# A change to a kernel

A Trainium2 kernel in raw Bass for eight cores. Each change is traced through the code before it is run; then its result is given, and at the end why.

## The inputs

From the reference program:

~~~python
kernel_name = 'mk_decoder_preln_d1_seqx_r8_63e151'
~~~

The reference program's inputs, by name, type and shape, before any split over the cores:

~~~text
x: float32 [4, 256, 256]
itok_BxS_13_99985: int32 [4, 256]
ctx_2048: float32 [4, 256, 256]
L0_attn_Wq: float32 [256, 512]
L0_attn_Wk: float32 [256, 128]
L0_attn_Wv: float32 [256, 128]
L0_attn_Wo: float32 [512, 256]
L0_attn_lambda_q1: float32 [16]
L0_attn_lambda_k1: float32 [16]
L0_attn_lambda_q2: float32 [16]
L0_attn_lambda_k2: float32 [16]
L0_attn_gn_w: float32 [512]
L0_attn_gn_b: float32 [512]
L0_ffn_router_w: float32 [8, 256]
L0_ffn_gate_w: float32 [8, 256, 176]
L0_ffn_up_w: float32 [8, 256, 176]
L0_ffn_down_w: float32 [8, 176, 256]
L0_ffn_s_gate_w: float32 [256, 352]
L0_ffn_s_gate_b: float32 [352]
L0_ffn_s_up_w: float32 [256, 352]
L0_ffn_s_up_b: float32 [352]
L0_ffn_s_down_w: float32 [352, 256]
L0_ffn_s_down_b: float32 [256]
~~~

## The kernel

This version passes the check below. Parts that the changes do not touch are left out, as marked.

~~~python
from contextlib import ExitStack
import numpy as np
import concourse.bass as bass
from concourse import mybir
F32 = mybir.dt.float32
F32R = mybir.dt.float32r
BF16 = mybir.dt.bfloat16
I32 = mybir.dt.int32
U32 = mybir.dt.uint32
ALU = mybir.AluOpType
ACT = mybir.ActivationFunctionType
AX_X = mybir.AxisListType.X
NCORES = 8
P = 128
NB, T, D = 4, 256, 256
NT, ND = T // P, D // P
H, KV, DH = 16, 4, 16
REP = H // KV
VW = 2 * DH
QC, KC = H * VW, KV * VW
NG = KV
NU = 2 * NG
LAMBDA_INIT = 0.2
EPS = 1e-5
E1, VOCAB = 4, 12500
E2, INNER = 8, 176
SI = 2 * INNER
HID = E2 * INNER + SI
NCH = (HID + P - 1) // P
LAST = HID - (NCH - 1) * P
MASKED = -1.0e30
C_COS, C_SIN = 0, NT * DH
C_IOTA = C_SIN + NT * DH
C_OWN0, C_OWN1 = C_IOTA + E2, C_IOTA + E2 + 1
C_EPS, C_HALF, C_PLUS_HALF = C_OWN1 + 1, C_OWN1 + 2, C_OWN1 + 3
C_SIGN = C_PLUS_HALF + 1
NCONST = C_SIGN + 2
S_GNW, S_GNB, S_LAM, NSMALL = 0, NG, 2 * NG, 2 * NG + 4 * DH
QA = REP * VW
QB = QC - QA
HGROUPS = [(11, 3), (0, 4), (4, 4), (8, 3)]
NSPLIT = len(HGROUPS) - 1
def build(nc, a, out):
    ctx = ExitStack()
    with ctx:
        def sb(name, shape, dt=F32):
            return ctx.enter_context(nc.sbuf_tensor(name, shape, dt))
        def sem(name):
            return ctx.enter_context(nc.semaphore(name))
# ... lines 50 to 52 left out
        with ExitStack() as raw:
            sgu, gu, dn = (raw.enter_context(nc.sbuf_tensor(name, shape, F32)) for name, shape in shapes)
        sgu_lo, gu_lo, dn_lo = (sb(name + "_lo", shape, F32R) for name, shape in shapes)
        sgu_hi = sb("sgu_hi", shapes[0][1], F32R)
        bias_in, bias = sb("bias_in", [3, 2, 2 * SI]), sb("bias", [1, D])
        const = sb("const", [P, NCONST])
        small = sb("small", [P, NSMALL])
        ident, blk = sb("ident", [P, P]), sb("blk", [P, P])
        ident_r = sb("ident_r", [P, P], F32R)
# ... lines 62 to 74 left out
        own_part = sb("own_part", [P, NG, NT, P])
        own = sb("own", [P, NG, P])
        y = sb("y", [P, NG, P])
        gstat, gmv = sb("gstat", [P, NG, 6]), sb("gmv", [P, NG, 2])
        gtmp = sb("gtmp", [P, 4, NG])
        x_own = sb("x_own", [P, D + 1])
        tok = sb("tok", [P, P], I32)
        reached, routed, half_routed = sb("reached", [P, E1 - 1, P]), sb("routed", [P, E1, P]), sb("half_routed", [P, E1, P])
        xb = sb("xb", [P, 2, D + 1])
# ... lines 84 to 95 left out
        with ExitStack() as lead_in:
            def sb_l(name, shape, dt=F32):
                return lead_in.enter_context(nc.sbuf_tensor(name, shape, dt))
            x_in, xt, wqkv = sb_l("x_in", [P, NT, D]), sb_l("xt", [P, ND, T]), sb_l("wqkv", [P, ND * (QC + 2 * KC)])
            w_at = tuple(ND * n for n in (0, KC, KC + QA, KC + QC, QC + 2 * KC))
            w_k, w_qa, w_qb, w_v = (wqkv[:, a0:a1].rearrange("p (c n) -> p c n", c=ND) for a0, a1 in zip(w_at, w_at[1:]))
            table, rope, qk = sb_l("table", [P, 2, NT, KC]), sb_l("rope", [P, 2, NT, QC + KC]), sb_l("qk", [P, NT, QC + KC])
        gu_hi = sb("gu_hi", shapes[1][1], F32R)
        with ExitStack() as attention:
            def sb_a(name, shape, dt=F32):
                return attention.enter_context(nc.sbuf_tensor(name, shape, dt))
            sums_t, inv_t = sb_a("sums_t", [P, 2 * T]), sb_a("inv_t", [P, 2 * T])
            parts_n = sb_a("parts_n", [P, 2, T])
            qt, kt = sb_a("qt", [P, H, T], F32R), sb_a("kt", [P, 2, KV, T], F32R)
            stack_q = sb_a("stack_q", [P, NT, H, 2, 4, DH], F32R)
            stack_k = sb_a("stack_k", [P, NT, KV, 2, 4, DH], F32R)
            probs_0, probs_1 = sb_a("probs_0", [P, 2, REP, 2, T]), sb_a("probs_1", [P, 2, REP, 2, P])
            v, v_second = sb_a("v", [P, NT, KC]), sb_a("v_second", [P, NT, KC])
        n_whole = HGROUPS[NSPLIT][1]
        dn_hi = sb("dn_hi", [P, NCH - n_whole, D], F32R)
        gate_t, gate_a, hid = sb("gate_t", [P, HID]), sb("gate_a", [P, HID]), sb("hid", [P, HID])
        ht, ht_whole = sb("ht", [P, 2, NCH - n_whole, P], F32R), sb("ht_whole", [P, n_whole, P])
        xm = gate_t[:, 0:ND * E1 * P].rearrange("p (c e t) -> p c e t", c=ND, e=E1)
        hm = gate_a[:, 0:ND * E1 * P].rearrange("p (c e t) -> p c e t", c=ND, e=E1)
        z_tanh, zh = (hid[:, k * D:(k + 1) * D] for k in range(2))
        bank = ctx.enter_context(nc.psum_tensor("bank", [P, 8, 512], F32))
        s_x, s_const, s_wk, s_wq, s_wv, s_small, s_own, s_tok = (
            sem("s_" + n) for n in ("x", "const", "wk", "wq", "wv", "small", "own", "tok"))
        s_wo, s_ctx, s_sgu, s_gu, s_dn, s_bias, s_out = (
            sem("s_" + n) for n in ("wo", "ctx", "sgu", "gu", "dn", "bias", "out"))
        f_ready, i_zero, i_ready, blk_ready, z_ready, c_ready = (
            sem(n) for n in ("f_ready", "i_zero", "i_ready", "blk_ready", "z_ready", "c_ready"))
        lam_sum, lam_exp, lam_ready, gn_ready = (sem(n) for n in ("lam_sum", "lam_exp", "lam_ready", "gn_ready"))
        a_aggr, a_var, a_rstd, a_xc, a_xt_mm, a_xt0, a_xt1 = (
            sem("a_" + n) for n in ("aggr", "var", "rstd", "xc", "xt_mm", "xt0", "xt1"))
        a_table, a_proj, a_v_mm, a_v, a_mul, a_rot, a_rot_b, a_hi, a_lo = (
            sem("a_" + n) for n in ("table", "proj", "v_mm", "v", "mul", "rot", "rot_b", "hi", "lo"))
        a_tk, a_kt0, a_kt1, a_qt1 = (sem("a_" + n) for n in ("tk", "kt0", "kt1", "qt1"))
        a_s, a_max, a_hi_m, a_shift = sem("a_s"), sem("a_max"), sem("a_hi_m"), sem("a_shift")
        a_tr, a_taken, a_kept = sem("a_tr"), sem("a_taken"), sem("a_kept")
        a_sum, a_pv, a_pv_read, a_inv = (
            sem("a_" + n) for n in ("sum", "pv", "pv_read", "inv"))
        a_ao, a_ao_last = sem("a_ao"), sem("a_ao_last")
        t_reached, t_routed = sem("t_reached"), sem("t_routed")
        (g_part, g_half, g_own, g_agg, g_off, g_dev, g_mm, g_eps, g_var, g_cen, g_y, g_y_last,
         g_wo, g_mean) = (
            sem("g_" + n) for n in ("part", "half", "own", "agg", "off", "dev", "mm", "eps", "var", "cen",
                                    "y", "y_last", "wo", "mean"))
        b_x, b_aggr, b_var, b_rstd, b_std, b_xc, b_tr, b_xm, b_xt, b_z, b_act, b_h, b_htr, b_hm, b_y = (
            sem("b_" + n) for n in ("x", "aggr", "var", "rstd", "std", "xc", "tr", "xm", "xt", "z", "act", "h", "htr", "hm",
                                    "y"))
        b_str, b_row, b_up, b_neg, b_re, b_tanh, b_hid, b_ctr, b_ct, b_down, b_out = (
            sem("b_" + n) for n in ("str", "row", "up", "neg", "re", "tanh", "hid", "ctr", "ct", "down", "out"))
        w_hi, w_lo, b_xl, b_cl, b_route, b_shared, b_bias_hi, b_bias, w_sum, w_mean, w_mean_ct = (
            sem(n) for n in ("w_hi", "w_lo", "b_xl", "b_cl", "b_route", "b_shared", "b_bias_hi", "b_bias", "w_sum", "w_mean", "w_mean_ct"))
        dve_done, pool_done = sem("dve_done"), sem("pool_done")
        S_RING, B_RING, SUM_BANK, O_BANK = (0, 1, 2), (3, 4, 5), 6, 7
        inv = bank[:, SUM_BANK, 0:2 * NU]
        XT_BANK, K_BANK, QA_BANK, QB_BANK, V_BANK, KT_BANK = (0, 1), 2, 3, (6, 7), 6, (1, 2)
        DEV_BANK, G_BANK, WO_BANK, WARM_BANK = (0, 4), (1, 3), 0, 2
        XM_BANK, Z_BANK, HM_BANK, Y_BANK, XN_BANK, STD_BANK = (4, 7), (5, 6), (4, 7), 3, (5, 0), 1
        SG_BANK, SU_BANK, EX_BANK, HT_BANK, DN_BANK = 5, 4, (6, 0, 1, 2, 4, 5, 6, 0), (3, 1, 2, 3), 7
        RT_BANK = 3
        top_e, gap, share, weight, first = (bank[:, RT_BANK, 384 + 8 * k:384 + 8 * (k + 1)] for k in range(5))
        ROUTER, SHARED_UP = slice(0, E2), slice(E2, E2 + SI)
        def columns(n):
            return slice(E2 * INNER, HID) if n == 0 else slice((n - 1) * INNER, n * INNER)
        S_USES = 6
        def score_bank(g, i):
            return bank[:, S_RING[(S_USES * g + i) % len(S_RING)], :]
        TR_0, S_00, TR_1, S_01, S_11, QUERY = 0, 1, 3, 4, 6, 8
        FIRST_USES = {TR_0: 2, S_00: 4, S_00 + 1: 5}
        QUERY_USES = ((0, 1), (3, 6))
        QUERIES_DVE = (1, 6, 13, 23)
        def ring_use(g, i):
            if g == 0 and i in FIRST_USES:
                return FIRST_USES[i]
            return 4 + 10 * min(g, 2) + 8 * max(g - 2, 0) + i
        def query_use(g, t):
            return QUERY_USES[g][t] if g < 2 else ring_use(g - 2, QUERY + t)
        def ring_bank(k):
            return bank[:, B_RING[k % len(B_RING)], :]
        def taken(k):
            if k in QUERIES_DVE:
                return a_qt1, QUERIES_DVE.index(k) + 1
            return a_taken, k + 1 - sum(q < k for q in QUERIES_DVE)
        BLOCKS = ((S_00, 0, 0), (S_01, 0, 1), (S_11, 1, 1))
        def prob(g, s, t, l):
            if s == 1:
                return probs_1[:, g % 2, :, l, :]
            return probs_0[:, g % 2, :, l, t * P:(t + 1) * P]
        def parts(j, t):
            if j == 0:
                dst, src, places = stack_k[:, t, :, :, :, :], qk[:, t, QC:], (slice(0, 2), 2)
            else:
                hs, cols = (slice(0, REP), slice(0, QA)) if j == 1 else (slice(REP, H), slice(QA, QC))
                dst, src, places = stack_q[:, t, hs, :, :, :], qk[:, t, cols], (slice(0, 4, 2), 1)
            dst = dst.rearrange("p g l v d -> p (g l) v d")
            return src.rearrange("p (m d) -> p m d", d=DH), dst[:, :, places[0], :], dst[:, :, places[1], :]
        W_SHARED, W_EXPERT, W_DOWN = 0, ND, ND + E2
        def piece(i):
            if i < W_EXPERT:
                return sgu[:, i, :], sgu_hi[:, i, :], sgu_lo[:, i, :]
            if i < W_DOWN:
                e = i - W_EXPERT
                return gu[:, e, :, :], gu_hi[:, e, :, :], gu_lo[:, e, :, :]
            c0, n = HGROUPS[i - W_DOWN]
            o = slice(at(i - W_DOWN), at(i - W_DOWN) + n)
            return dn[:, c0:c0 + n, :], dn_hi[:, o, :], dn_lo[:, c0:c0 + n, :]
        def at(j):
            return sum(n for _, n in HGROUPS[:j])
        def low_piece(engine, i):
            w, hi, lo = piece(i)
            return engine.tensor_tensor(lo, w, hi.bitcast(F32), ALU.subtract)
        HALVES = (slice(0, NG - 1), slice(NG - 1, NG))
        ON_POOL = NG - 2
        def summed_halves(g):
            return (a_ao, g + 1) if g < ON_POOL else (a_ao_last, g - ON_POOL + 1)
        block = ctx.enter_context(nc.Block())
        @block.sync
        def _(sp):
            sp.dma_start(x_in[:, :, :], a["x"]).then_inc(s_x, 16)
            sp.dma_start(const[:, :], a["consts"]).then_inc(s_const, 16)
            sp.dma_start(wqkv[:, w_at[2]:w_at[3]], a["wqkv"][:, w_at[2]:w_at[3]]).then_inc(s_wq, 16)
            sp.dma_start(wqkv[:, w_at[3]:], a["wqkv"][:, w_at[3]:]).then_inc(s_wv, 16)
            sp.dma_start(x_own[:, 0:D], a["x_own"]).then_inc(s_own, 16)
            sp.dma_start(tok[:, :], a["tok"]).then_inc(s_tok, 16)
            sp.dma_start(wo[:, :, 0:D], a["wo"]).then_inc(s_wo, 16)
            sp.dma_start(sgu[:, :, :], a["sgu"]).then_inc(s_sgu, 16)
            sp.dma_start(bias_in[:, :, :], a["bias_in"]).then_inc(s_bias, 16)
            sp.dma_start(bias[:, :], a["bias"]).then_inc(s_bias, 16)
            sp.dma_start(ct[:, :, :, 0:D], a["ctx"]).then_inc(s_ctx, 16)
            for e in range(0, E2, 2):
                sp.dma_start(gu[:, e:e + 2, :, :], a["gu"][:, e:e + 2, :, :]).then_inc(s_gu, 16)
            rows = a["dn"][0:(NCH - 1) * P, :].rearrange("(c p) d -> p c d", p=P)
            sp.dma_start(dn[:, 0:NCH - 1, :], rows).then_inc(s_dn, 16)
            sp.dma_start(dn[0:LAST, NCH - 1, :], a["dn"][(NCH - 1) * P:, :]).then_inc(s_dn, 16)
            sp.wait_ge(b_out, 1)
            sp.dma_start(out, result[:, :]).then_inc(s_out, 16)
            sp.wait_ge(s_out, 16)
        @block.gpsimd
        def _(pool):
            eps, minus_half = const[:, C_EPS:C_EPS + 1], const[:, C_HALF:C_HALF + 1]
            pool.memset(ident[:, :], 0.0).then_inc(i_zero, 1)
            pool.wait_ge(i_zero, 1)
# ... lines 241 to 249 left out
            ins.then_inc(z_ready, 1)
            pool.wait_ge(s_const, 16)
            pool.wait_ge(a_aggr, NT)
            pool.tensor_tensor(var_a[:, :], mv_a[:, :, 1], eps.to_broadcast([P, NT]), ALU.add).then_inc(a_var, 1)
# ... lines 254 to 257 left out
            for k, c0 in enumerate((C_COS, C_SIN)):
                pool.tensor_tensor(
                    table[:, k, :, :].rearrange("p t (m d) -> p t m d", d=DH),
                    const[:, c0:c0 + NT * DH].rearrange("p (t d) -> p t d", t=NT).unsqueeze(2).to_broadcast(
                        [P, NT, KC // DH, DH]),
                    rstd_a[:, :].unsqueeze(2).unsqueeze(3).to_broadcast([P, NT, KC // DH, DH]), ALU.mult
                    ).then_inc(a_table, 1)
            for l in range(2):
                pool.memset(kt[:, l, :, :].bitcast(F32), 0.0).then_inc(z_ready, 1)
            pool.wait_ge(s_small, 16)
            pool.tensor_scalar(gn[:, :, :], small[:, 0:2 * NG].rearrange("p (k g) -> p k g", k=2),
                               1.0 - LAMBDA_INIT, None, ALU.mult).then_inc(gn_ready, 1)
            pool.wait_ge(blk_ready, 1)
            pool.tensor_tensor(centre[:, :], ident[:, :], blk[:, :], ALU.subtract).then_inc(gn_ready, 1)
            def routes():
                pool.wait_ge(s_tok, 16)
                for e in range(1, E1):
                    pool.tensor_scalar(reached[:, e - 1, :], tok[:, :], float(e * (VOCAB // E1)), None, ALU.is_ge
                                       ).then_inc(t_reached, 1)
                pool.tensor_scalar(routed[:, E1 - 1, :], tok[:, :], float((E1 - 1) * (VOCAB // E1)), None, ALU.is_ge
                                   ).then_inc(t_reached, 1)
                pool.tensor_scalar(routed[:, 0, :], tok[:, :], float(VOCAB // E1), None, ALU.is_lt).then_inc(t_reached, 1)
                pool.wait_ge(t_reached, E1 + 1)
                pool.tensor_tensor(routed[:, 1:E1 - 1, :], reached[:, 0:E1 - 2, :], reached[:, 1:, :], ALU.subtract
                                   ).then_inc(t_routed, 1)
                pool.wait_ge(t_routed, 1)
                pool.tensor_tensor(half_routed[:, :, :].rearrange("p e t -> p (e t)"), routed[:, :, :].rearrange("p e t -> p (e t)"),
                                   const[:, C_PLUS_HALF:C_PLUS_HALF + 1].to_broadcast([P, E1 * P]), ALU.mult
                                   ).then_inc(t_routed, 1)
            routes()
            for t in range(NT):
                pool.wait_ge(a_mul, t + 1)
                pool.tensor_tensor(qk[:, t, QA:QC], rope[:, 0, t, QA:QC], rope[:, 1, t, QA:QC], ALU.add
                                   ).then_inc(a_rot_b, 1)
            def shift(g, t):
                pool.wait_ge(a_max, S_USES * g + (2 if t == 0 else S_USES))
                heads = slice(REP * g, REP * (g + 1))
                high, rest = (stack_q[:, t, heads, :, 3, k] for k in range(2))
                pool.tensor_scalar(high, nmax[:, g % 2, t, :, :], 1.0, None, ALU.mult).then_inc(a_hi_m, 1)
                pool.wait_ge(a_hi_m, NT * g + t + 1)
                pool.tensor_tensor(rest, nmax[:, g % 2, t, :, :], high.bitcast(F32), ALU.subtract).then_inc(a_shift, 1)
            def attended(g):
                pool.wait_ge(a_pv_read, g + 1)
                pool.tensor_tensor(ao[:, g, :], parts_n[:, 0, :], parts_n[:, 1, :], ALU.add).then_inc(a_ao, 1)
            def own_tokens(g):
                pool.wait_ge(*summed_halves(g))
                for t, col in ((0, C_OWN0), (1, C_OWN1)):
                    pool.tensor_tensor(own_part[:, g, t, :], ao[:, g, t * P:(t + 1) * P],
                                       const[:, col:col + 1].to_broadcast([P, P]), ALU.mult).then_inc(g_part, 1)
                pool.wait_ge(g_part, 2 * g + 2)
                pool.tensor_tensor(own[:, g, :], own_part[:, g, 0, :], own_part[:, g, 1, :], ALU.add).then_inc(g_own, 1)
            def low(i):
                pool.wait_ge(w_hi, i + 1)
                low_piece(pool, i).then_inc(w_lo, 1)
            def past(g, i):
                first, s, t = BLOCKS[i]
                for l in range(2):
                    pool.wait_ge(*taken(ring_use(g, first + l)))
                    block = prob(g, s, t, l)
                    pool.affine_select(block, block, [[0, REP], [1, P]], ALU.is_ge, 0.0, base=0, channel_multiplier=-1
                                       ).then_inc(a_kept, 1)
            shift(0, 0)
            shift(0, 1)
            for g in range(NG):
# ... lines 322 to 324 left out
                if g == 0:
                    pool.wait_ge(a_v, 1)
                    pool.wait_ge(lam_ready, 1)
                    pool.tensor_tensor(v_second[:, :, :].rearrange("p t c -> p (t c)"),
                                       v[:, :, :].rearrange("p t c -> p (t c)"),
                                       lam[:, 5:6].to_broadcast([P, NT * KC]), ALU.mult).then_inc(a_v, 1)
                for i in ((0,), (1,), (2,), ())[g]:
                    low(i)
# ... lines 333 to 351 left out
            for k in range(2):
# ... lines 353 to 357 left out
                if k == 1:
                    pool.tensor_tensor(std[:, :], var_b[:, k:k + 1], rstd_b[:, k:k + 1], ALU.mult).then_inc(b_std, 1)
                    pool.wait_ge(b_std, 1)
                    pool.tensor_tensor(std_parts[:, 0:2], std[:, :].to_broadcast([P, 2]), const[:, C_SIGN:C_SIGN + 2],
                                       ALU.mult).then_inc(b_std, 1)
                    pool.wait_ge(b_std, 2)
                    pool.tensor_tensor(std_parts[:, 2:3], std[:, :], std_parts[:, 0:1].bitcast(F32), ALU.subtract
                                       ).then_inc(b_std, 1)
                pool.tensor_scalar(half_b[:, k:k + 1], rstd_b[:, k:k + 1], 0.5, None, ALU.mult).then_inc(pool_done, 1)
                pool.wait_ge(pool_done, 2 * k + 1)
                pool.tensor_tensor(half_sq[:, k:k + 1], half_b[:, k:k + 1], rstd_b[:, k:k + 1], ALU.mult
                                   ).then_inc(pool_done, 1)
                if k == 1:
                    pool.wait_ge(pool_done, 2 * k + 2)
                    pool.tensor_scalar(quarter_sq[:, :], half_sq[:, 1:2], 0.5, None, ALU.mult).then_inc(pool_done, 1)
                for i in (range(6, W_DOWN), range(W_DOWN, W_DOWN + NSPLIT))[k]:
                    low(i)
        @block.scalar
        def _(act):
            act.dma_start(wqkv[:, 0:w_at[2]], a["wqkv"][:, 0:w_at[2]]).then_inc(s_wk, 16)
            act.dma_start(small[:, :], a["small"]).then_inc(s_small, 16)
            act.preload_act_table(ACT.Exp)
            act.wait_ge(a_xt_mm, 1)
            act.activation(xt[:, :, 0:P], bank[:, XT_BANK[0], 0:D].rearrange("p (c t) -> p c t", c=ND), ACT.Copy
                           ).then_inc(a_xt0, 1)
            act.wait_ge(lam_sum, 1)
            act.activation(lam[:, 2:4], lam[:, 0:2], ACT.Exp).then_inc(lam_exp, 1)
            def high(j):
                act.wait_ge(a_rot if j < 2 else a_rot_b, j % 2 + 1)
                for t in range(NT) if j < 2 else (j - 2,):
                    src, hi, lo = parts(min(j, 2), t)
                    n = src.shape[1]
                    ins = act.activation(hi, src.unsqueeze(2).to_broadcast([P, n, 2, DH]), ACT.Copy)
                ins.then_inc(a_hi, 1)
            def keys(t):
                act.wait_ge(a_tk, t + 1)
                act.wait_ge(z_ready, 3)
                for l in range(t, 2):
                    r = slice(64 * l, 64 * l + 64)
                    ins = act.activation(kt[r, l, :, t * P:(t + 1) * P],
                                         bank[r, KT_BANK[t], :].rearrange("p (g s) -> p g s", g=KV), ACT.Copy)
                ins.then_inc(a_kt0, 1)
            def queries(g, k):
                act.wait_ge(a_tr, k + 1)
                act.activation(qt[:, REP * g:REP * (g + 1), 0:P], ring_bank(k).rearrange("p (h s) -> p h s", h=REP), ACT.Copy
                               ).then_inc(a_taken, 1)
            def values():
                act.wait_ge(a_v_mm, 1)
                act.wait_ge(a_rstd, 1)
                for t in range(NT):
                    ins = act.activation(v[:, t, :], bank[:, V_BANK, t * KC:(t + 1) * KC], ACT.Copy,
                                         scale=rstd_a[:, t:t + 1])
                ins.then_inc(a_v, 1)
            def shifted(g, t):
                k = ring_use(g, (TR_0, TR_1)[t])
                act.wait_ge(a_tr, k + 1)
                act.activation(qt[:, REP * g:REP * (g + 1), t * P:(t + 1) * P],
                               ring_bank(k).rearrange("p (h s) -> p h s", h=REP), ACT.Copy).then_inc(a_taken, 1)
            def exps(g, i):
                first, s, t = BLOCKS[i]
                if g >= 2:
                    act.wait_ge(a_pv, g - 1)
                for l in range(2):
                    k = ring_use(g, first + l)
                    act.wait_ge(a_tr, k + 1)
                    act.activation(prob(g, s, t, l), ring_bank(k).rearrange("p (h s) -> p h s", h=REP), ACT.Exp,
                                   scale=DH ** -0.5).then_inc(a_taken, 1)
            def high_piece(i):
                w, hi, _ = piece(i)
                act.activation(hi, w, ACT.Copy).then_inc(w_hi, 1)
# ... lines 428 to 454 left out
            def row_means(rows, at, n, sums):
                act.wait_ge(w_sum, sums)
                return act.activation(rows, row_sum[:, at:at + n].rearrange("p (a n) -> p a n", a=rows.shape[1]), ACT.Copy,
                                      scale=1.0 / D)
# ... lines 459 to 473 left out
            for g in range(NG - 1):
                act.wait_ge(g_var, 1)
                act.wait_ge(g_cen, g + 1)
                act.activation(y[:, g, :], own[:, g, :], ACT.Identity, scale=gtmp[:, 3, g:g + 1],
                               bias=gn[:, 1, g:g + 1]).then_inc(g_y, 1)
            def residual(k, b):
                act.wait_ge(b_xc, ND * (k + 1))
                act.activation(xb[:, k, :], bank[:, b, 0:D + 1], ACT.Copy).then_inc(b_x, 1)
# ... lines 482 to 506 left out
            def gate(n):
                src = bank[:, SG_BANK, 0:SI] if n == 0 else bank[:, EX_BANK[n - 1], 0:INNER]
                act.wait_ge(b_up, max(n + 1, 2))
                act.activation(gate_t[:, columns(n)], src, ACT.Tanh, scale=half_b[:, 1:2]).then_inc(b_tanh, 1)
# ... lines 511 to 535 left out
        def _(dve):
            steps, turn = [0], [0]
            def mark(ins):
                ins.then_inc(dve_done, 1)
                steps[0] += 1
            def settle():
                dve.wait_ge(dve_done, steps[0])
            def apart():
                k = turn[0] = (turn[0] + 1) % 64
                dve.tensor_copy(passed[:, k:k + 1], one_col)
            one_col = filler[:, 0:1]
            dve.memset(filler[:, :], 1.0).then_inc(f_ready, 1)
            mark(dve.memset(one[:, :], 1.0))
            dve.memset(ones[:, :], 1.0).then_inc(f_ready, 1)
            mark(dve.memset(blk[:, :], 0.0))
            settle()
            for k in range(P // VW):
                rows = slice(k * VW, (k + 1) * VW)
                ins = dve.memset(blk[rows, rows], 1.0 / VW)
            ins.then_inc(blk_ready, 1)
            mark(dve.memset(dn[LAST:, NCH - 1, :], 0.0))
            dve.wait_ge(s_x, 16)
            before = steps[0]
            for t in range(NT):
                mark(dve.bn_stats(stat_a[:, t, :], x_in[:, t, :]))
            for t in range(NT):
                dve.wait_ge(dve_done, before + t + 1)
                dve.bn_aggr(mv_a[:, t, :], stat_a[:, t, :]).then_inc(a_aggr, 1)
            for t in range(NT):
                dve.wait_ge(a_aggr, t + 1)
                dve.tensor_scalar(x_in[:, t, :], x_in[:, t, :], mv_a[:, t, 0:1], None, ALU.subtract).then_inc(a_xc, 1)
            dve.wait_ge(i_ready, 1)
            dve.tensor_copy(ident_r[:, :], ident[:, :])
            dve.tensor_copy(ident_b[:, :], ident[:, :]).then_inc(c_ready, 1)
            dve.wait_ge(a_xt_mm, 2)
            dve.tensor_copy(xt[:, :, P:], bank[:, XT_BANK[1], 0:D].rearrange("p (c t) -> p c t", c=ND)
                            ).then_inc(a_xt1, 1)
            lams = small[:, S_LAM:].rearrange("p (k d) -> p k d", d=DH)
            dve.wait_ge(s_small, 16)
            for k in range(2):
                mark(dve.tensor_tensor(lams[:, 2 * k, :], lams[:, 2 * k, :], lams[:, 2 * k + 1, :], ALU.mult))
            settle()
            dve.tensor_reduce(lam[:, 0:2], lams[:, 0:4:2, :], AX_X, ALU.add).then_inc(lam_sum, 1)
            def rotate(j, which=range(2)):
                dve.wait_ge(a_proj, j + 1)
                if j < 2:
                    src = bank[:, K_BANK if j == 0 else QA_BANK, 0:NT * P].rearrange("p (t c) -> p t c", t=NT)
                    cols = slice(QC, QC + KC) if j == 0 else slice(0, QA)
                    products = [rope[:, k, :, cols] for k in range(2)]
                    factors = [table[:, k, :, :] for k in range(2)]
                else:
                    src = bank[:, QB_BANK[j - 2], 0:QB].rearrange("p (r c) -> p r c", c=KC)
                    products = [rope[:, k, j - 2, QA:].rearrange("p (r c) -> p r c", c=KC)[:, 0:QB // KC, :] for k in range(2)]
                    factors = [table[:, k, j - 2, :].unsqueeze(1).to_broadcast([P, QB // KC, KC]) for k in range(2)]
                dve.wait_ge(a_table, 2)
                if 0 in which:
# ... lines 592 to 597 left out
                if j < 2:
                    mark(sin)
                    settle()
                    dve.tensor_tensor(qk[:, :, cols], rope[:, 0, :, cols], rope[:, 1, :, cols], ALU.add
                                      ).then_inc(a_rot, 1)
                else:
                    sin.then_inc(a_mul, 1)
            def low(j):
                dve.wait_ge(a_hi, j + 1)
                for t in range(NT) if j < 2 else (j - 2,):
                    src, hi, lo = parts(min(j, 2), t)
                    ins = dve.tensor_tensor(lo, src, hi[:, :, 0, :].bitcast(F32), ALU.subtract)
                ins.then_inc(a_lo, 1)
            def keys():
                dve.wait_ge(a_tk, 2)
                dve.wait_ge(z_ready, 3)
                dve.tensor_copy(kt[0:64, 0, :, P:], bank[0:64, KT_BANK[1], :].rearrange("p (g s) -> p g s", g=KV)
                                ).then_inc(a_kt1, 1)
            def queries(g):
                k = query_use(g, 1)
                dve.wait_ge(a_tr, k + 1)
                dve.tensor_copy(qt[:, REP * g:REP * (g + 1), P:], ring_bank(k).rearrange("p (h s) -> p h s", h=REP)
                                ).then_inc(a_qt1, 1)
            def maxima(g, i):
                dve.wait_ge(a_s, S_USES * g + i + 1)
                if i < 2:
                    out = nmax[:, g % 2, 0, 2 * i:2 * i + 2, :].rearrange("p h l -> p (h l)")
                else:
                    out = nmax[:, g % 2, 1, i - 2, :]
                n = out.shape[1]
                dve.tensor_reduce(out, score_bank(g, i).rearrange("p (m s) -> p m s", m=n), AX_X, ALU.max, negate=True
                                  ).then_inc(a_max, 1)
            def invert(g):
                dve.wait_ge(a_sum, g + 1)
                mark(dve.transpose(sums_t[:, :], bank[:, SUM_BANK, :]))
                settle()
                mark(dve.reciprocal(inv, sums_t[:, 0:2 * T:VW]))
                settle()
                dve.transpose(inv_t[:, :].rearrange("p (b r) -> p b r", r=VW),
                              inv.unsqueeze(2).to_broadcast([P, 2 * NU, VW])).then_inc(a_inv, 1)
            def normalise(g):
                dve.wait_ge(a_inv, g + 1)
                dve.wait_ge(a_pv, g + 1)
                if g > 0:
                    dve.wait_ge(*summed_halves(g - 1))
                dve.tensor_tensor(parts_n[:, :, :].rearrange("p l t -> p (l t)"), bank[:, O_BANK, :], inv_t[:, :], ALU.mult
                                  ).then_inc(a_pv_read, 1)
            def add_halves(g):
                dve.wait_ge(a_pv_read, g + 1)
                dve.tensor_tensor(ao[:, g, :], parts_n[:, 0, :], parts_n[:, 1, :], ALU.add).then_inc(a_ao_last, 1)
            def row_sums(loaded, rows, at, n, first=0):
                dve.wait_ge(loaded, 16)
                dve.tensor_reduce(row_sum[:, at:at + n], rows[:, first:first + n, 0:D], AX_X, ALU.add).then_inc(w_sum, 1)
            def group_stats(g):
                dve.wait_ge(*summed_halves(g))
                mark(dve.bn_stats(gstat[:, g, :], ao[:, g, :]))
            def group_aggr(g):
                settle()
                apart()
                dve.bn_aggr(gmv[:, g, :], gstat[:, g, :]).then_inc(g_agg, 1)
            def group_means(k, gs):
                dve.wait_ge(g_off, k + 1)
                dev = bank[:, DEV_BANK[k], gs]
                dve.tensor_scalar(gtmp[:, 1, gs], dev, dev, None, ALU.mult).then_inc(g_dev, 1)
            def group_vars(k, gs):
                dve.wait_ge(g_mm, k + 1)
                dve.tensor_scalar(gtmp[:, 2, gs], bank[:, G_BANK[k], 0:2 * NG].rearrange("p (g s) -> p g s", s=2)[:, gs, 1],
                                  EPS, None, ALU.add).then_inc(g_eps, 1)
                mark(dve.tensor_copy(gtmp[:, 0, gs], bank[:, G_BANK[k], 0:2 * NG].rearrange("p (g s) -> p g s", s=2)[:, gs, 0]))
            def centred(g):
                dve.tensor_scalar(own[:, g, :], own[:, g, :], gtmp[:, 0, g:g + 1], gn[:, 0, g:g + 1], ALU.subtract,
                                  ALU.mult).then_inc(g_cen, 1)
# ... lines 670 to 738 left out
            def norm(k):
                src = bank[:, (WO_BANK, Y_BANK)[k], :]
                for c in range(ND):
                    cols = slice(c * P, (c + 1) * P)
                    dve.tensor_scalar(xc[:, k, cols], src[:, cols], src[:, D:D + 1], None, ALU.subtract).then_inc(b_xc, 1)
            def norm_stats(k):
                dve.wait_ge(b_xc, ND * (k + 1))
                mark(dve.bn_stats(stat_b[:, k, :], xc[:, k, :]))
            def variance(k):
                dve.bn_aggr(mv_b[:, k, :], stat_b[:, k, :]).then_inc(b_aggr, 1)
            FIRST_HALF, SECOND_HALF = slice(0, E1 // 2), slice(E1 // 2, E1)
            def masked(dst, src, mask, done, halves=(FIRST_HALF, SECOND_HALF)):
                for es in halves:
                    dve.tensor_tensor(dst[:, es, :], src.unsqueeze(1).to_broadcast([P, E1 // 2, P]), mask[:, es, :],
                                      ALU.mult).then_inc(done, 1)
# ... lines 754 to 778 left out
            norm_stats(1)
            settle()
            apart()
            variance(1)
# ... lines 783 to 787 left out
            def gated(n):
                src = bank[:, SG_BANK, 0:SI] if n == 0 else bank[:, EX_BANK[n - 1], 0:INNER]
                dve.wait_ge(b_tanh, n + 1)
                mark(dve.scalar_tensor_tensor(gate_a[:, columns(n)], gate_t[:, columns(n)], 1.0, src, ALU.add, ALU.mult))
                done.append(steps[0])
            def hidden(n):
                up = bank[:, SU_BANK, SHARED_UP] if n == 0 else bank[:, EX_BANK[n - 1], INNER:2 * INNER]
                dve.wait_ge(dve_done, done[n])
                if n == 0:
                    dve.wait_ge(b_shared, 1)
                dve.scalar_tensor_tensor(hid[:, columns(n)], gate_a[:, columns(n)],
                                         half_sq[:, 1:2] if n == 0 else comb[:, n - 1:n], up, ALU.mult, ALU.mult
                                         ).then_inc(b_hid, 1)
            def low_hidden(j):
                c0, n = HGROUPS[j]
                dve.wait_ge(b_ct, j + 1)
                whole = n - (c0 + n == NCH)
                src = bank[:, HT_BANK[j], 0:n * P].rearrange("p (c t) -> p c t", c=n)
                hi, lo = (ht[:, k, at(j):at(j) + n, :] for k in range(2))
                ins = dve.tensor_tensor(lo[:, 0:whole, :], src[:, 0:whole, :], hi[:, 0:whole, :].bitcast(F32),
                                        ALU.subtract)
                if whole < n:
                    ins = dve.tensor_tensor(lo[0:LAST, whole, :], src[0:LAST, whole, :],
                                            hi[0:LAST, whole, :].bitcast(F32), ALU.subtract)
                ins.then_inc(b_cl, 1)
            dve.wait_ge(b_route, 1)
            dve.wait_ge(b_x, 2)
            mark(dve.max(top[:, :], bank[:, SU_BANK, ROUTER]))
            settle()
            apart()
            mark(dve.max_index(top_i[:, :], top[:, :], bank[:, SU_BANK, ROUTER]))
            mark(dve.tensor_scalar(gap[:, 0:1], top[:, 0:1], top[:, 1:2], None, ALU.subtract))
            settle()
            mark(dve.tensor_copy(top_e, top_i[:, :]))
            dve.tensor_scalar(gap[:, 1:2], top[:, 1:2], top[:, 0:1], None, ALU.subtract).then_inc(b_neg, 1)
            dve.wait_ge(b_re, 1)
            dve.wait_ge(pool_done, 5)
            mark(dve.tensor_scalar(weight[:, 0:2], share[:, 0:2], 1.0, quarter_sq[:, :], ALU.add, ALU.mult))
            settle()
            apart()
            iota = const[:, C_IOTA:C_IOTA + E2]
            mark(dve.tensor_scalar(first, iota, top_e[:, 0:1], weight[:, 0:1], ALU.is_equal, ALU.mult))
            mark(dve.tensor_scalar(second[:, :], iota, top_e[:, 1:2], weight[:, 1:2], ALU.is_equal, ALU.mult))
            settle()
            mark(dve.tensor_tensor(comb[:, :], first, second[:, :], ALU.add))
            gated(0)
# ... lines 834 to 837 left out
                if n < E2:
                    gated(n + 1)
                hidden(n)
                if n in (3, 6, 8):
                    low_hidden((3, 6, 8).index(n))
            dve.wait_ge(b_x, 2)
            dve.wait_ge(b_down, 1)
            dve.tensor_tensor(result[:, :], bank[:, DN_BANK, 0:D], xb[:, 1, 0:D], ALU.add).then_inc(b_out, 1)
        @block.tensor
        def _(pe):
            def warm(b, n):
                for _ in range(n):
                    pe.matmul(bank[:, b, :], filler[:, 0:P], filler[:, :], start=True, stop=True)
            def transposed(o, src, n):
                for c in range(n):
                    last = pe.transpose(o[:, c * P:(c + 1) * P], src[:, c * P:(c + 1) * P], ident[:, :])
                return last
            pe.wait_ge(f_ready, 1)
            warm(7, 8)
            pe.wait_ge(i_ready, 1)
            for t in range(NT):
                pe.wait_ge(a_xc, t + 1)
                transposed(bank[:, XT_BANK[t], :], x_in[:, t, :], ND).then_inc(a_xt_mm, 1)
            def projection(t, o, w, cs=range(ND)):
                pe.wait_ge((a_xt0, a_xt1)[t], 1)
                for c in cs:
                    last = pe.matmul(o, xt[:, c, t * P:(t + 1) * P], w[:, c, :], start=c == 0, stop=c == ND - 1)
                return last
            def keys(t):
                pe.wait_ge(z_ready, 3)
                pe.wait_ge(a_lo, 1)
                for g in range(KV):
                    last = pe.matmul(bank[:, KT_BANK[t], g * P:(g + 1) * P],
                                     stack_k[:, t, g, :, :, :].rearrange("p l v d -> p (l v d)"), ident_r[:, :],
                                     start=True, stop=True)
                last.then_inc(a_tk, 1)
            def transposed_queries(g, t, k):
                if k >= len(B_RING):
                    pe.wait_ge(*taken(k - len(B_RING)))
                for h in range(REP):
                    last = pe.matmul(ring_bank(k)[:, h * P:(h + 1) * P],
                                     stack_q[:, t, REP * g + h, :, :, :].rearrange("p l v d -> p (l v d)"),
                                     ident_r[:, :], start=True, stop=True)
                last.then_inc(a_tr, 1)
            def queries(g, t):
                pe.wait_ge(a_lo, 2 if g == 0 else 3 + t)
                transposed_queries(g, t, query_use(g, t))
            def shifted(g, t):
                pe.wait_ge(a_shift, NT * g + t + 1)
                transposed_queries(g, t, ring_use(g, (TR_0, TR_1)[t]))
# ... lines 888 to 903 left out
            def scores_t(g, i, l):
                first, s, t = BLOCKS[i]
                k = ring_use(g, first + l)
                pe.wait_ge(*taken(k - len(B_RING)))
                pe.wait_ge(*taken(ring_use(g, (TR_0, TR_1)[t])))
                o = ring_bank(k).rearrange("p (h s) -> p h s", h=REP)
                masked = s == t and g == NG - 1
                if masked:
                    pe.matmul(o, mask[:, :], ident_b[:, :].unsqueeze(1).to_broadcast([P, REP, P]), start=True, stop=False,
                              skip_group_check=True)
                pe.matmul(o, kt[:, l, g, s * P:(s + 1) * P], qt[:, REP * g:REP * (g + 1), t * P:(t + 1) * P],
                          start=not masked, stop=True, skip_group_check=True).then_inc(a_tr, 1)
            def weighted(g, o, weights, s):
                for l, w in enumerate(weights):
                    for h in range(REP):
                        dst = bank[VW * h:VW * (h + 1), o, l * T:(l + 1) * T]
                        if s == 0:
                            last = pe.matmul(dst, w, probs_0[:, g % 2, h, l, :], start=l == 0, stop=False,
                                             skip_group_check=True)
                        else:
                            last = pe.matmul(dst[:, P:], w, probs_1[:, g % 2, h, l, :], start=False, stop=True,
                                             skip_group_check=True)
                return last
# ... lines 927 to 942 left out
            def valued(g, s):
                if s == 0:
                    pe.wait_ge(*(a_v, 2) if g == 0 else (a_pv_read, g))
                last = weighted(g, O_BANK, [x[:, s, VW * g:VW * (g + 1)] for x in (v, v_second)], s)
                if s == 1:
                    last.then_inc(a_pv, 1)
            def outputs(g):
                for part in (summed, valued):
                    for s in range(NT):
                        part(g, s)
            def group_mean(k, gs):
                pe.wait_ge(g_agg, gs.stop)
                n = slice(2 * gs.start, 2 * gs.stop)
                pe.matmul(bank[:, DEV_BANK[k], gs], centre[:, :], gmv[:, gs, 0], start=True, stop=True,
                          skip_group_check=True).then_inc(g_off, 1)
                pe.matmul(bank[:, G_BANK[k], n], blk[:, :], gmv[:, gs, :].rearrange("p g s -> p (g s)"), start=True,
                          stop=False, skip_group_check=True)
            def group_var(k, gs):
                pe.wait_ge(g_dev, k + 1)
                pe.matmul(bank[:, G_BANK[k], 2 * gs.start + 1:2 * gs.stop:2], blk[:, :], gtmp[:, 1, gs], start=False, stop=True,
                          skip_group_check=True).then_inc(g_mm, 1)
            pe.wait_ge(s_wk, 16)
            for t in range(NT):
                last = projection(t, bank[:, K_BANK, t * KC:(t + 1) * KC], w_k)
            last.then_inc(a_proj, 1)
            for t in range(NT):
                last = projection(t, bank[:, QA_BANK, t * QA:(t + 1) * QA], w_qa)
            last.then_inc(a_proj, 1)
            pe.wait_ge(s_wq, 16)
            projection(0, bank[:, QB_BANK[0], 0:QB], w_qb).then_inc(a_proj, 1)
            projection(1, bank[:, QB_BANK[1], 0:QB], w_qb, range(ND - 1))
            pe.wait_ge(c_ready, 2)
            keys(0)
            keys(1)
            queries(0, 0)
            queries(0, 1)
            projection(1, bank[:, QB_BANK[1], 0:QB], w_qb, range(ND - 1, ND)).then_inc(a_proj, 1)
            pe.wait_ge(a_kt0, 1)
            scores(0, 0)
            scores(0, 1)
            pe.wait_ge(a_kt0, NT)
            pe.wait_ge(a_kt1, 1)
            scores(0, 2)
            pe.wait_ge(s_wv, 16)
            pe.wait_ge(a_mul, 1)
            for t in range(NT):
                last = projection(t, bank[:, V_BANK, t * KC:(t + 1) * KC], w_v)
            last.then_inc(a_v_mm, 1)
            scores(0, 3)
# ... lines 992 to 1041 left out
            group_mean(0, HALVES[0])
            warm(WARM_BANK, 2)
            group_var(0, HALVES[0])
            pe.wait_ge(w_mean, 1)
            pe.matmul(bank[:, WO_BANK, 0:D + 1], ident[:, :], x_own[:, :], start=True, stop=False, skip_group_check=True)
            warm(WARM_BANK, 4)
            group_mean(1, HALVES[1])
            warm(WARM_BANK, 1)
            group_var(1, HALVES[1])
            pe.wait_ge(w_mean, 2)
# ... lines 1052 to 1056 left out
            def gates(h, cs, es=range(E1)):
                cols = slice(h * P, (h + 1) * P)
                for c in cs:
                    for e in es:
                        pe.wait_ge(b_xm, 2 * c + 1 + e // (E1 // 2))
                        last = pe.matmul(bank[:, Z_BANK[h], 0:P], xm[:, c, e, :], ct[:, c, e, cols],
                                         start=c == 0 and e == 0, stop=c == ND - 1 and e == E1 - 1)
                if c == ND - 1 and e == E1 - 1:
                    last.then_inc(b_z, 1)
            def downs(c, es):
                pe.wait_ge(w_mean_ct, 1 + c)
                for e in es:
                    pe.wait_ge(b_hm, 2 * c + 1 + e // (E1 // 2))
                    last = pe.matmul(bank[:, Y_BANK, 0:D + 1], hm[:, c, e, :], ct[:, c, e, :], start=False,
                                     stop=c == ND - 1 and e == E1 - 1, skip_group_check=True)
                return last
            def centred_t(k, banks):
                for c in range(ND):
                    pe.wait_ge(b_xc, ND * k + c + 1)
                    pe.transpose(bank[:, banks[c], 0:P], xc[:, k, c * P:(c + 1) * P], ident[:, :]).then_inc(b_tr, 1)
            def gated_t(h):
                pe.wait_ge(b_h, h + 1)
                pe.transpose(bank[:, HM_BANK[h], 0:P], zh[:, h * P:(h + 1) * P], ident[:, :]).then_inc(b_htr, 1)
# ... lines 1080 to 1098 left out
            def low_part(i):
                pe.wait_ge(w_lo, i + 1)
            def high_rows(o, lhs, rhs, start):
                pe.matmul(o, lhs, rhs[0], start=start, stop=False, skip_group_check=True)
                pe.matmul(o, lhs, rhs[1], start=False, stop=False, skip_group_check=True)
            def split(o, lhs, rhs, start, stop):
                high_rows(o, lhs[0], rhs, start)
                return pe.matmul(o, lhs[1], rhs[0], start=False, stop=stop, skip_group_check=True)
            def deviations():
                pe.wait_ge(b_std, 3)
                pe.transpose(bank[0:3, STD_BANK, 0:P], std_parts[:, :].bitcast(F32), ident[:, :]).then_inc(b_str, 1)
            def shared_bias(o, k):
                return pe.matmul(o, std_rows[:, :], bias_rows[:, k * SI:(k + 1) * SI], start=False,
                                 stop=True, skip_group_check=True)
            def shared_product(o, cols):
                for c in range(ND):
                    low_part(W_SHARED + c)
                    pe.wait_ge(b_xt, c + 1)
                    high_rows(o, xnt[:, 0, c, :], (sgu_hi[:, c, cols], sgu_lo[:, c, cols]), c == 0)
                for c in range(ND):
                    pe.wait_ge(b_xl, c + 1)
                    last = pe.matmul(o, xnt[:, 1, c, :], sgu_hi[:, c, cols], start=False, stop=False,
                                     skip_group_check=True)
                return last
# ... lines 1123 to 1125 left out
            def expert(n):
                low_part(W_EXPERT + n - 1)
                if n > 4:
                    pe.wait_ge(b_hid, 1 if n < 7 else n - 5)
                for c in range(ND):
                    last = split(bank[:, EX_BANK[n - 1], 0:2 * INNER], [xnt[:, k, c, :] for k in range(2)],
                                 (gu_hi[:, n - 1, c, :], gu_lo[:, n - 1, c, :]), c == 0, c == ND - 1)
                last.then_inc(b_up, 1)
            def hidden_t(j, ready):
                c0, n = HGROUPS[j]
                pe.wait_ge(b_hid, ready)
                if j == NSPLIT:
                    pe.wait_ge(b_cl, 1)
                for c in range(c0, c0 + n):
                    r = P if c < NCH - 1 else LAST
                    last = pe.transpose(bank[0:r, HT_BANK[j], (c - c0) * P:(c - c0 + 1) * P], hid[:, c * P:c * P + r],
                                        ident[:, :])
                last.then_inc(b_ctr, 1)
# ... lines 1144 to 1195 left out
def by_partition(w):
    return np.ascontiguousarray(w.reshape(w.shape[0] // P, P, w.shape[1]).transpose(1, 0, 2))
def kernel(**inputs):
# ... lines 1199 to 1225 left out
    aps = {name: nc.dram_tensor("dram_" + name, arr.shape, mybir.dt.from_np(arr.dtype), kind="ExternalInput").ap()
           for name, arr in in_maps[0].items()}
    out = nc.dram_tensor("out", (P, D), F32, kind="ExternalOutput").ap()
# ... lines 1229 to 1233 left out
~~~

## The check

Each version is built for the chip and then run in the instruction-level simulator with its race detector on. The run must end, and the outputs must be finite and agree with the reference within bounds. A version can fail by a data race, a semaphore race, a deadlock, NaN or inf, wrong values, a read of memory that it has not written, or a refusal by the build. The simulator fills memory that was never written with NaN and refuses most reads of bytes that still belong to an earlier tile.

## Change 1, to the kernel above

~~~diff
--- before.py
+++ after.py
@@ -214,7 +214,8 @@
         block = ctx.enter_context(nc.Block())
         @block.sync
         def _(sp):
-            sp.dma_start(x_in[:, :, :], a["x"]).then_inc(s_x, 16)
+            for t in range(NT):
+                sp.dma_start(x_in[:, t, :], a["x"][:, t, :]).then_inc(s_x, 16)
             sp.dma_start(const[:, :], a["consts"]).then_inc(s_const, 16)
             sp.dma_start(wqkv[:, w_at[2]:w_at[3]], a["wqkv"][:, w_at[2]:w_at[3]]).then_inc(s_wq, 16)
             sp.dma_start(wqkv[:, w_at[3]:], a["wqkv"][:, w_at[3]:]).then_inc(s_wv, 16)
@@ -374,9 +375,9 @@
                     low(i)
         @block.scalar
         def _(act):
+            act.preload_act_table(ACT.Exp)
             act.dma_start(wqkv[:, 0:w_at[2]], a["wqkv"][:, 0:w_at[2]]).then_inc(s_wk, 16)
             act.dma_start(small[:, :], a["small"]).then_inc(s_small, 16)
-            act.preload_act_table(ACT.Exp)
             act.wait_ge(a_xt_mm, 1)
             act.activation(xt[:, :, 0:P], bank[:, XT_BANK[0], 0:D].rearrange("p (c t) -> p c t", c=ND), ACT.Copy
                            ).then_inc(a_xt0, 1)
@@ -554,14 +555,11 @@
                 ins = dve.memset(blk[rows, rows], 1.0 / VW)
             ins.then_inc(blk_ready, 1)
             mark(dve.memset(dn[LAST:, NCH - 1, :], 0.0))
-            dve.wait_ge(s_x, 16)
-            before = steps[0]
             for t in range(NT):
+                dve.wait_ge(s_x, 16 * (t + 1))
                 mark(dve.bn_stats(stat_a[:, t, :], x_in[:, t, :]))
-            for t in range(NT):
-                dve.wait_ge(dve_done, before + t + 1)
+                settle()
                 dve.bn_aggr(mv_a[:, t, :], stat_a[:, t, :]).then_inc(a_aggr, 1)
-            for t in range(NT):
                 dve.wait_ge(a_aggr, t + 1)
                 dve.tensor_scalar(x_in[:, t, :], x_in[:, t, :], mv_a[:, t, 0:1], None, ALU.subtract).then_inc(a_xc, 1)
             dve.wait_ge(i_ready, 1)
@@ -853,7 +851,7 @@
                     last = pe.transpose(o[:, c * P:(c + 1) * P], src[:, c * P:(c + 1) * P], ident[:, :])
                 return last
             pe.wait_ge(f_ready, 1)
-            warm(7, 8)
+            warm(7, 13)
             pe.wait_ge(i_ready, 1)
             for t in range(NT):
                 pe.wait_ge(a_xc, t + 1)
@@ -963,11 +961,11 @@
                           skip_group_check=True).then_inc(g_mm, 1)
             pe.wait_ge(s_wk, 16)
             for t in range(NT):
-                last = projection(t, bank[:, K_BANK, t * KC:(t + 1) * KC], w_k)
-            last.then_inc(a_proj, 1)
-            for t in range(NT):
-                last = projection(t, bank[:, QA_BANK, t * QA:(t + 1) * QA], w_qa)
-            last.then_inc(a_proj, 1)
+                last_k = projection(t, bank[:, K_BANK, t * KC:(t + 1) * KC], w_k)
+                if t == NT - 1:
+                    last_k.then_inc(a_proj, 1)
+                last_q = projection(t, bank[:, QA_BANK, t * QA:(t + 1) * QA], w_qa)
+            last_q.then_inc(a_proj, 1)
             pe.wait_ge(s_wq, 16)
             projection(0, bank[:, QB_BANK[0], 0:QB], w_qb).then_inc(a_proj, 1)
             projection(1, bank[:, QB_BANK[1], 0:QB], w_qb, range(ND - 1))
~~~

### Trace

1. The diff, hunk by hunk.
- Sync: the single load of `x_in` becomes NT=2 loads, one per `t`. Each adds 16 to `s_x`.
- Scalar: `preload_act_table(ACT.Exp)` moves ahead of two DMA issues.
- Vector: the wait on `s_x` moves inside the loop as 16*(t+1). `before` is dropped, and `bn_stats`, `bn_aggr` and the subtraction are fused per `t`. This touches `stat_a`, `mv_a`, `x_in`, `dve_done`, `a_aggr` and `a_xc`.
- Tensor: `warm(7, 8)` becomes `warm(7, 13)` on bank 7.
- Tensor: the K and QA projections interleave by `t`. This touches banks 2 and 3 and `a_proj`.

2. Shapes of the new loads. `x_in` is [P, NT, D] = [128, 2, 256], so `x_in[:, t, :]` is [128, 256] with the partition in dim 0. `a["x"][:, t, :]` has the same shape. The destinations are disjoint: columns 0..255 and 256..511 of each row. The operands are legal, and the last dim is a contiguous run.

3. How does `s_x` count? Sync issues DMA 0, then DMA 1, with no wait between `sp.dma_start(x_in[:, t, :], a["x"][:, t, :]).then_inc(s_x, 16)` at t=0 and at t=1. Both can be in flight. The Trainium skill's page on DMA says that a DMA runs on up to 16 engines that finish independently, each posting +1. With 128 partitions k is 16, so each DMA posts sixteen separate increments.

The old kernel posted 16 in all and waited for 16, so only a complete load could meet that wait. The new total is 32, with waits at 16 and 32.

4. First trip, t=0: `dve.wait_ge(s_x, 16 * (t + 1))` waits for 16. Suppose engines 0..14 have posted for DMA 0, engine 15 is behind, and engine 0 has already finished DMA 1. The count is 15 + 1 = 16, and the wait passes. Engine 15's partitions of `x_in[:, 0, :]` (92..95 and 124..127) have not landed.

`dve.bn_stats(stat_a[:, 0, :], x_in[:, 0, :])` then reads them. Does queue order close this? The increments are strongly ordered only within one SDMA engine, so engine 0's DMA 0 share precedes its DMA 1 share, but engine 15 is bound to nothing on engine 0. The skill's DMA page names exactly this case of two DMAs in flight on one semaphore, and asks for one semaphore per in-flight slot. No other line makes Sync or Vector wait for DMA 0 alone, so the suspicion stays open and is a finding.

5. Last trip, t=1: the wait is for 32, the whole total of both DMAs. Only complete landing of both meets it, so the second half is sound. The fault of step 4 belongs to the wait at 16, which increments of DMA 0 and DMA 1 can both meet.

6. Is the fused Vector body ordered? `mark` adds one to `dve_done` and to `steps[0]`. With `steps[0]` = n before the loop, t=0 makes it n+1 and `settle()` waits for n+1, so `bn_aggr` sees finished statistics. `dve.wait_ge(a_aggr, t + 1)` waits for 1, then the subtraction reads `mv_a[:, 0, 0:1]`.

At t=1 the values are n+2 and 2. The subtraction overwrites `x_in[:, t, :]` after `bn_stats` read it, behind the `settle()` wait. All `a_aggr` increments come from Vector in order. Pool's `pool.wait_ge(a_aggr, NT)` still needs both, so each hazard here has its wait.

7. Was `before` used later? The printed lines after it do not name it, and its only printed consumer was the removed wait. The removed `dve.wait_ge(dve_done, before + t + 1)` is replaced by `settle()` in the same trip. Nothing is lost.

8. The table preload now leads the Scalar stream. Its neighbours are two DMA issues into `wqkv` and `small`, neither of which it touches. The first ACTIVATE still waits on `a_xt_mm`.

9. Does the longer warm-up disturb a bank? `warm(7, 13)` writes bank 7 from `filler`, after `pe.wait_ge(f_ready, 1)`. That increment is made by the `filler` memset, the first of the two in Vector's order. The next printed users of bank 7 are QB at t=1, by the same engine, and later engines behind `a_proj`. TensorE matmuls complete in program order, each here with `start=True, stop=True`. Five more change only time.

10. Projections with KC = QA = 128. The order is now K t=0 (bank 2, columns 0..127), QA t=0 (bank 3, columns 0..127), K t=1 (bank 2, columns 128..255), QA t=1 (bank 3, columns 128..255).

Could the `start` at K t=1 spoil K t=0? It clears bits and not data, and K t=0 had already stopped at c=1, so its sums remain. The same holds in bank 3, so no open group is cut.

11. `a_proj` becomes 1 on `last_k` at t=1, when both halves of bank 2 are complete, and 2 on `last_q` after the loop. `rotate(0)` waits for 1 and reads bank 2 while QA t=1 writes bank 3, which are different banks. `rotate(1)` waits for 2.

Does `w_qa` arrive before QA t=0? `pe.wait_ge(s_wk, 16)` covers `wqkv[:, 0:w_at[2]]`, which holds both K and QA. `xt` at t=0 is behind `a_xt0`, and at t=1 behind `a_xt1`.

Is there a cycle? `a_xt1` needs `a_xt_mm` at 2, and both transposes precede every projection on TensorE, so none forms.

12. Waits for partial counts of other shared DMA semaphores, such as `s_gu`, are not in the printed lines, so how the race detector treated such a count before cannot be settled here.

13. Weighing. The Vector rewrite, the warm-up, the preload move and the projections all close by a named wait or by bank separation. The remaining fault is the wait for 16 on `s_x`, which sixteen of thirty-two unordered increments can meet. It is met first, at the opening of Vector's data work. A semaphore race is the forecast. The stale read of `x_in` behind it is only possible on some schedules, while the ambiguity of the wait is there on all. A pass would need the detector to treat DMAs of one queue as finishing in order.

Verdict before the run: it fails with a semaphore race (chance of passing: 33 in 100).

### Result

The version failed with a semaphore race.

~~~text
SemaphoreRace: DVE (I-462) waits for semaphore $100 s_x >= 16, which can be met by SP (I-52) (incremented it to 16) and also by SP (I-53) (incremented it to 32): on hardware the wait may pass after either.
~~~

## Trying a fix

Step 4 of the trace found this. DVE (I-462) is its t=0 wait for `s_x` >= 16, and SP (I-52) and SP (I-53) are the two `x_in` loads. Each load needs its own semaphore; a Sync wait between them would serialise what the change splits.

~~~diff
--- before.py
+++ after.py
@@ -122,4 +122,5 @@
         s_x, s_const, s_wk, s_wq, s_wv, s_small, s_own, s_tok = (
             sem("s_" + n) for n in ("x", "const", "wk", "wq", "wv", "small", "own", "tok"))
+        x_loaded = (s_x, sem("s_x_second"))
         s_wo, s_ctx, s_sgu, s_gu, s_dn, s_bias, s_out = (
             sem("s_" + n) for n in ("wo", "ctx", "sgu", "gu", "dn", "bias", "out"))
@@ -216,5 +217,5 @@
         def _(sp):
             for t in range(NT):
-                sp.dma_start(x_in[:, t, :], a["x"][:, t, :]).then_inc(s_x, 16)
+                sp.dma_start(x_in[:, t, :], a["x"][:, t, :]).then_inc(x_loaded[t], 16)
             sp.dma_start(const[:, :], a["consts"]).then_inc(s_const, 16)
             sp.dma_start(wqkv[:, w_at[2]:w_at[3]], a["wqkv"][:, w_at[2]:w_at[3]]).then_inc(s_wq, 16)
@@ -557,5 +558,5 @@
             mark(dve.memset(dn[LAST:, NCH - 1, :], 0.0))
             for t in range(NT):
-                dve.wait_ge(s_x, 16 * (t + 1))
+                dve.wait_ge(x_loaded[t], 16)
                 mark(dve.bn_stats(stat_a[:, t, :], x_in[:, t, :]))
                 settle()
~~~

Each semaphore now gains 16 from one load only, so a wait for 16 is met by that load landed whole, and both loads may still be in flight together. One more semaphore is taken, and the pool likely has room. A left-out wait on `s_x` would now cover the first half alone. The fused statistics and the interleaved projections have not run past this point, but their waits close. A pass is the likelier outcome. Chance of passing: 86 in 100.

The patched version passed the check.

The run confirms that one semaphore per load removes the ambiguity, and that the added semaphore fits. The patch cures the fault: each wait is met by its own load landed whole, though the patched version was not run on a chip. It gives up no overlap and no part of the change. The remaining hunks passed together and none was tested alone. The forecast's remark on left-out waits on `s_x` rests on lines not printed.

## Why change 1 failed

The deciding rule is from the Trainium skill's page on DMA: a load's engines finish independently, each adding 1, and the page asks for one semaphore per in-flight slot. On a chip, `bn_stats` at `t` = 0 could read stale rows of `x_in[:, 0, :]` (not run). Before the change, one load supplied all 16 that the wait asked for.

The trace in hindsight. The forecast of a semaphore race was right. Steps 4 and 5 decided it and hold: the message objects to the wait for 16, and 32 is the whole total of both loads.

The result settles the doubt in step 13 about the detector: it does not take the increments of these two loads, issued on one queue and sharing `s_x`, to land in order. Step 12 concerns left-out waits on semaphores such as `s_gu`; the result does not speak of them. The patched version keeps the Vector rewrite, the longer warm-up, the preload move and the interleaved projections. Its pass agrees with the trace's clearing of them, but it tests them only together.

To carry over. When one load is split into several that share a semaphore and are issued without a wait between them, check each wait for less than the full total: increments of a later load can meet it.
